# Attention value projection: the fp16 low half is formed by a TensorE accumulation and a ScalarE copy instead of a VectorE subtraction

A Trainium2 kernel in raw Bass, reviewed for correctness before it was run.

## The reference

~~~python
import numpy as np
import jax
import jax.numpy as jnp
def _softmax(x, axis=-1):
    return jax.nn.softmax(x, axis=axis)
def _gelu(x):
    return jax.nn.gelu(x, approximate=True)
def _silu(x):
    return jax.nn.silu(x)
def _sigmoid(x):
    return jax.nn.sigmoid(x)
def _layernorm(x, axis=-1, eps=1e-05):
    m = jnp.mean(x, axis=axis, keepdims=True)
    v = jnp.var(x, axis=axis, keepdims=True)
    return (x - m) / jnp.sqrt(v + eps)
def _scatter_add(tgt, idx, src, axis=0):
    return tgt.at[idx].add(src)
def _segment_sum(src, seg, n):
    return jax.ops.segment_sum(src, seg, n)
kernel_name = 'mk_hybrid_d1_jaxref_r4_5007ac'
def setup_inputs(seed: int=0):
    np.random.seed(seed)
    _w = jnp.asarray
    def _L0_attn_a_setup():
        import jax, jax.numpy as jnp
        import numpy as np
        key = jax.random.key(seed)
        k1, k2 = jax.random.split(key, 2)
        B, T, C = (8, 512, 256)
        x = jax.random.normal(k1, (B, T, C), dtype=jnp.float32)
        W = jax.random.normal(k2, (C, C), dtype=jnp.float32) * (1.0 / np.sqrt(C))
        b = jnp.zeros((C,), dtype=jnp.float32)
        return {'x': x, 'W': W, 'b': b}
    _L0_attn_a_in = _L0_attn_a_setup()
    def _L0_attn_b_setup():
        import jax, jax.numpy as jnp
        import numpy as np
        B, S, HID = (2, 1024, 256)
        NH, HD, W = (16, 64, 128)
        ROPE_THETA = 10000.0
        def _apply_rope(x):
            s, d = (x.shape[2], x.shape[3])
            pos = jnp.arange(s, dtype=jnp.float32)
            inv_freq = 1.0 / ROPE_THETA ** (jnp.arange(0, d, 2, dtype=jnp.float32) / d)
            ang = pos[:, None] * inv_freq[None, :]
            cos = jnp.tile(jnp.cos(ang), (1, 2))[None, None]
            sin = jnp.tile(jnp.sin(ang), (1, 2))[None, None]
            x1, x2 = jnp.split(x, 2, axis=-1)
            rot = jnp.concatenate([-x2, x1], axis=-1)
            return x * cos + rot * sin
        key = jax.random.key(seed)
        ks = jax.random.split(key, 9)
        sc = 0.02
        return {'hidden_states': jax.random.normal(ks[0], (B, S, HID), dtype=jnp.float32), 'Wq': jax.random.normal(ks[1], (NH * HD, HID), dtype=jnp.float32) * sc, 'bq': jnp.zeros((NH * HD,), dtype=jnp.float32), 'Wk': jax.random.normal(ks[2], (NH * HD, HID), dtype=jnp.float32) * sc, 'bk': jnp.zeros((NH * HD,), dtype=jnp.float32), 'Wv': jax.random.normal(ks[3], (NH * HD, HID), dtype=jnp.float32) * sc, 'bv': jnp.zeros((NH * HD,), dtype=jnp.float32), 'Wo': jax.random.normal(ks[4], (HID, NH * HD), dtype=jnp.float32) * sc, 'bo': jnp.zeros((HID,), dtype=jnp.float32)}
    _L0_attn_b_in = _L0_attn_b_setup()
    def _L0_ffn_setup():
        import jax, jax.numpy as jnp
        import numpy as np
        DIM = 256
        def _reference_tuple_inner(x, W_r, W_k, W_v, mu_r, mu_k):
            B, T, C = x.shape
            x_prev = jnp.concatenate([jnp.zeros((B, 1, C), x.dtype), x[:, :-1, :]], axis=1)
            xr = mu_r * x + (1.0 - mu_r) * x_prev
            xk = mu_k * x + (1.0 - mu_k) * x_prev
            r = jax.nn.sigmoid(jnp.einsum('btc,dc->btd', xr, W_r))
            k = jnp.einsum('btc,dc->btd', xk, W_k)
            k_act = jnp.square(jax.nn.relu(k))
            out = r * jnp.einsum('btc,dc->btd', k_act, W_v)
            new_state = x[:, -1, :]
            return (out, new_state)
        key = jax.random.key(seed)
        ks = jax.random.split(key, 6)
        B, T, C = (8, 512, DIM)
        x = jax.random.normal(ks[0], (B, T, C), dtype=jnp.float32)
        s = 1.0 / np.sqrt(C)
        W_r = jax.random.uniform(ks[1], (C, C), jnp.float32, -s, s)
        W_k = jax.random.uniform(ks[2], (C, C), jnp.float32, -s, s)
        W_v = jax.random.uniform(ks[3], (C, C), jnp.float32, -s, s)
        mu_r = jax.random.uniform(ks[4], (C,), jnp.float32)
        mu_k = jax.random.uniform(ks[5], (C,), jnp.float32)
        return {'x': x, 'W_r': W_r, 'W_k': W_k, 'W_v': W_v, 'mu_r': mu_r, 'mu_k': mu_k}
    _L0_ffn_in = _L0_ffn_setup()
    _d = {'L0_attn_a_x': _L0_attn_a_in['x'], 'L0_attn_a_W': _L0_attn_a_in['W'], 'L0_attn_a_b': _L0_attn_a_in['b'], 'L0_attn_b_Wq': _L0_attn_b_in['Wq'], 'L0_attn_b_bq': _L0_attn_b_in['bq'], 'L0_attn_b_Wk': _L0_attn_b_in['Wk'], 'L0_attn_b_bk': _L0_attn_b_in['bk'], 'L0_attn_b_Wv': _L0_attn_b_in['Wv'], 'L0_attn_b_bv': _L0_attn_b_in['bv'], 'L0_attn_b_Wo': _L0_attn_b_in['Wo'], 'L0_attn_b_bo': _L0_attn_b_in['bo'], 'L0_ffn_W_r': _L0_ffn_in['W_r'], 'L0_ffn_W_k': _L0_ffn_in['W_k'], 'L0_ffn_W_v': _L0_ffn_in['W_v'], 'L0_ffn_mu_r': _L0_ffn_in['mu_r'], 'L0_ffn_mu_k': _L0_ffn_in['mu_k']}
    _x0 = _d['L0_attn_a_x']
    _d['L0_attn_a_x'] = jax.random.normal(jax.random.fold_in(jax.random.key(seed), 1), (4, 2048, 256), dtype=_x0.dtype)
    del _x0
    return _d
def reference(L0_attn_a_x, L0_attn_a_W, L0_attn_a_b, L0_attn_b_Wq, L0_attn_b_bq, L0_attn_b_Wk, L0_attn_b_bk, L0_attn_b_Wv, L0_attn_b_bv, L0_attn_b_Wo, L0_attn_b_bo, L0_ffn_W_r, L0_ffn_W_k, L0_ffn_W_v, L0_ffn_mu_r, L0_ffn_mu_k):
    def _L0_attn_a_ref(x, W, b):
        import jax, jax.numpy as jnp
        import numpy as np
        v = jnp.einsum('btc,dc->btd', x, W) + b
        B, T, C = x.shape
        y = jnp.broadcast_to(v[:, 1:2, :], (B, T, C))
        return y
    def _L0_attn_b_ref(hidden_states, Wq, bq, Wk, bk, Wv, bv, Wo, bo):
        import jax, jax.numpy as jnp
        import numpy as np
        B, S, HID = (2, 1024, 256)
        NH, HD, W = (16, 64, 128)
        ROPE_THETA = 10000.0
        def _apply_rope(x):
            s, d = (x.shape[2], x.shape[3])
            pos = jnp.arange(s, dtype=jnp.float32)
            inv_freq = 1.0 / ROPE_THETA ** (jnp.arange(0, d, 2, dtype=jnp.float32) / d)
            ang = pos[:, None] * inv_freq[None, :]
            cos = jnp.tile(jnp.cos(ang), (1, 2))[None, None]
            sin = jnp.tile(jnp.sin(ang), (1, 2))[None, None]
            x1, x2 = jnp.split(x, 2, axis=-1)
            rot = jnp.concatenate([-x2, x1], axis=-1)
            return x * cos + rot * sin
        b, s, _ = hidden_states.shape
        def proj(Wm, bm):
            y = hidden_states @ Wm.T + bm
            return y.reshape(b, s, NH, HD).transpose(0, 2, 1, 3)
        q = _apply_rope(proj(Wq, bq))
        k = _apply_rope(proj(Wk, bk))
        v = proj(Wv, bv)
        nb = s // W
        qb = q.reshape(b, NH, nb, W, HD)
        kb = k.reshape(b, NH, nb, W, HD)
        vb = v.reshape(b, NH, nb, W, HD)
        zpad = jnp.zeros_like(kb[:, :, :1])
        kcat = jnp.concatenate([jnp.concatenate([zpad, kb[:, :, :-1]], axis=2), kb], axis=3)
        vcat = jnp.concatenate([jnp.concatenate([zpad, vb[:, :, :-1]], axis=2), vb], axis=3)
        scale = 1.0 / jnp.sqrt(jnp.asarray(HD, dtype=q.dtype))
        scores = jnp.einsum('bhnqd,bhnkd->bhnqk', qb, kcat) * scale
        qi = jnp.arange(W)[:, None]
        kj = jnp.arange(2 * W)[None, :]
        band = (kj >= qi) & (kj <= qi + W)
        nidx = jnp.arange(nb)[:, None, None]
        valid = band[None] & ((nidx > 0) | (kj[None] >= W))
        scores = jnp.where(valid[None, None], scores, jnp.asarray(-1e+30, scores.dtype))
        attn = jax.nn.softmax(scores, axis=-1)
        ctx = jnp.einsum('bhnqk,bhnkd->bhnqd', attn, vcat)
        merged = ctx.reshape(b, NH, s, HD).transpose(0, 2, 1, 3).reshape(b, s, NH * HD)
        return merged @ Wo.T + bo
    def _L0_ffn_ref(x, W_r, W_k, W_v, mu_r, mu_k):
        import jax, jax.numpy as jnp
        import numpy as np
        DIM = 256
        def _reference_tuple_inner(x, W_r, W_k, W_v, mu_r, mu_k):
            B, T, C = x.shape
            x_prev = jnp.concatenate([jnp.zeros((B, 1, C), x.dtype), x[:, :-1, :]], axis=1)
            xr = mu_r * x + (1.0 - mu_r) * x_prev
            xk = mu_k * x + (1.0 - mu_k) * x_prev
            r = jax.nn.sigmoid(jnp.einsum('btc,dc->btd', xr, W_r))
            k = jnp.einsum('btc,dc->btd', xk, W_k)
            k_act = jnp.square(jax.nn.relu(k))
            out = r * jnp.einsum('btc,dc->btd', k_act, W_v)
            new_state = x[:, -1, :]
            return (out, new_state)
        return _reference_tuple_inner(x, W_r, W_k, W_v, mu_r, mu_k)[0]
    x = L0_attn_a_x
    x = x + _L0_attn_a_ref(_layernorm(x, axis=-1), L0_attn_a_W, L0_attn_a_b)
    x = x + _L0_ffn_ref(_layernorm(x, axis=-1), L0_ffn_W_r, L0_ffn_W_k, L0_ffn_W_v, L0_ffn_mu_r, L0_ffn_mu_k)
    x = x + _L0_attn_b_ref(_layernorm(x, axis=-1), L0_attn_b_Wq, L0_attn_b_bq, L0_attn_b_Wk, L0_attn_b_bk, L0_attn_b_Wv, L0_attn_b_bv, L0_attn_b_Wo, L0_attn_b_bo)
    x = x + _L0_ffn_ref(_layernorm(x, axis=-1), L0_ffn_W_r, L0_ffn_W_k, L0_ffn_W_v, L0_ffn_mu_r, L0_ffn_mu_k)
    return x
_drawn_inputs = setup_inputs
def setup_inputs(seed=0):
    import zlib
    import numpy as np
    out = dict(_drawn_inputs(seed))
    spreads = {'L0_attn_a_b': (0.0, 0.1),
     'L0_attn_b_bq': (0.0, 0.8),
     'L0_attn_b_bk': (0.0, 0.8),
     'L0_attn_b_bv': (0.0, 0.1),
     'L0_attn_b_bo': (0.0, 0.1)}
    factors = {'L0_attn_b_Wq': 8.0, 'L0_attn_b_Wk': 8.0, 'L0_ffn_mu_r': 5.47}
    for name, (base, spread) in spreads.items():
        noise = np.random.default_rng([zlib.crc32(name.encode()), seed]).standard_normal(out[name].shape)
        drawn = base * np.exp(spread * noise) if base else spread * noise
        out[name] = jnp.asarray(drawn.astype(out[name].dtype))
    for name, factor in factors.items():
        out[name] = (out[name] * factor).astype(out[name].dtype)
    return out
~~~

## The kernel before

This version passed the check below.

Parts that the change does not touch are left out, as marked.

~~~python
from collections import namedtuple
from contextlib import ExitStack
import concourse.bass as bass
import numpy as np
from concourse import mybir
F32 = mybir.dt.float32
F32R = mybir.dt.float32r
F16 = mybir.dt.float16
BF16 = mybir.dt.bfloat16
U32 = mybir.dt.uint32
U8 = mybir.dt.uint8
ALU = mybir.AluOpType
ACT = mybir.ActivationFunctionType
AX = mybir.AxisListType
P = 128
BATCH, SEQ, C = 4, 2048, 256
NBLK = BATCH * SEQ // P
BPB = SEQ // P
CK = C // P
EPS = 1e-5
HEADS, HD = 16, 64
QKV = HEADS * HD
GROUP = 4
NG = HEADS // GROUP
SCALE = 1.0 / float(np.sqrt(HD))
MASKED = -1e30
W_TOP = 2.0**4
O_TOP = 2.0**10
S_LEAST = 2.0**-16
O_LEAST = 2.0**-40
BIAS_SHARE = 2.0**-8
EXPONENT = 0x7F800000
class Need:
    def __init__(self, eng):
        self.eng = eng
    def __call__(self, sem, count):
        if not isinstance(count, int) or count > 0:
            self.eng.wait_ge(sem, count)
def identity(nc, pool, tile, made, n=1):
    nc.gpsimd.memset(tile[:, :], 0.0).then_inc(made, 1)
    pool.wait_ge(made, n)
    nc.gpsimd.affine_select(out=tile[:, :], in_=tile[:, :], compare_op=ALU.not_equal, fill=1.0,
                            base=0, pattern=[[-1, P]], channel_multiplier=1).then_inc(made, 1)
FfnStage = namedtuple("FfnStage", "sync gpsimd vector scalar tensor power eps zero ready moved stores CHUNKS SLOTS "
                      "VALUED valued mix_made low_made r_done relu_made act_made gated_made x_made")
AttentionStage = namedtuple("AttentionStage", "sync gpsimd vector scalar tensor STEPS XT_ALL PT_ALL v_done v_low stored "
                            "xt_in q_roped s_done p_low pt_in top_made ctx_made x_made RB")
PREPARED = {"raw": 0, "w_h": 32768, "w_l": 45056, "wo_h": 57344, "wo_l": 61440}
F = 65536
D = F + 118912
PREPARED["w_all"] = D
FIRST = {"x": F, "xn": F + 24576, "behind": F + 32768, "mix": F + 49184, "mix_h": F + 57376, "mix_l0": F + 73760,
         "mix_l1": F + 81952, "relu": F + 90144, "va": F + 90144, "act": F + 94240, "gate": F + 102432,
         "gated": F + 110624, "wa": D, "ba": D + 2048, "w_raw": D + 3072, "vb": D + 7168}
ATTENTION = {"xt": F, "ctx": F + 8192, "x_ln": F + 16384, "x_halves": F + 20480, "qt": F + 24576, "k_by": F + 32768,
             "q_by": F + 40960, "k_first": F + 49184, "q_first": F + 51232, "bv_wide": F + 49184, "x_res": F + 53280,
             "kt": F + 57376, "prob": F + 69664, "v_h": F + 77856, "v_l": F + 84096, "halves": F + 90240,
             "pt": F + 106624, "c_halves": F + 114816, "tables": D, "masks": D + 8192, "rows": D + 10240,
             "bias_parts": D + 10496, "out_bias": D + 11008}
SECOND = {"x": PREPARED["w_h"], "xn": F, "mix": F + 16384, "mix_l1": F + 24576, "behind": F + 32768,
          "mix_h": F + 57376, "relu": F + 73760, "mix_l0": D, "act": F + 90240, "gate": F + 98432,
          "gated": PREPARED["raw"]}
ARENA = D + 12032
def placed(offsets, low):
    return {name: low + offset for name, offset in offsets.items()}
def ffn_constants(nc, stack):
    def sb(what, shape, dt=F32):
        return stack.enter_context(nc.sbuf_tensor(f"ffn_{what}", shape, dt))
    return (sb("w_h", [P, 2, CK, C], F32R), sb("w_l", [P, 2, CK, C], F32R), sb("w_v", [P, CK, C]),
            sb("mu", [P, 2, CK]), sb("mu_rest", [P, 2, CK]), sb("ident", [P, P]))
def ffn_stage(nc, stack, name, x_in, x_out, tiles, place, banks, first=None, weights=None, value=None, side=None,
              past=None):
    CB = 4
    N = CB * P
    CHUNKS = NBLK // CB
    CPB = CHUNKS // BATCH
    SLOTS = 6
    AHEAD = 4
    R, K = 0, 1
    HIGH, LOW = 0, 1
    TERMS = ((HIGH, HIGH), (LOW, HIGH), (HIGH, LOW))
    MATRIX_NTH = {K: 0, R: 1}
    T_NTH = (1, 0)
    BEHIND_LAST = (3, 1)
    MIXED_LAST = (2, 3)
    if value is not None:
        MIX_NTH = {(R, 0): 0, (K, 1): 1, (K, 0): 2, (R, 1): 3}
        MIX_LAST = {K: 2, R: 3}
        K_NTH, R_NTH = (1, 0), (0, 1)
    else:
        MIX_NTH = {(K, 1): 0, (K, 0): 1, (R, 0): 2, (R, 1): 3}
        MIX_LAST = {K: 1, R: 3}
        K_NTH, R_NTH = (0, 1), (1, 0)
    VALUED = 2 * CHUNKS
    def sem(what):
        return stack.enter_context(nc.semaphore(f"{name}_{what}"))
    def sb(what, shape, dt=F32):
        if what in place:
            return nc.alloc_sbuf_tensor_at(f"{name}_{what}", shape, dt, offset=place[what])
        return stack.enter_context(nc.sbuf_tensor(f"{name}_{what}", shape, dt))
# ... lines 101 to 132 left out
    WR, WK = range(2)
# ... lines 134 to 160 left out
    READY = 3 if weights is None else 5
# ... lines 162 to 230 left out
    def gpsimd(pool):
# ... lines 232 to 258 left out
        def take(c, h):
            if real(c):
# ... lines 261 to 263 left out
                nc.gpsimd.tensor_tensor(x[:, c % SLOTS, 2 * h:2 * h + 2, :], x[:, c % SLOTS, 2 * h:2 * h + 2, :], row,
                                        ALU.add).then_inc(valued, 1)
        def step(c):
            if value is not None:
# ... lines 268 to 277 left out
    def vector(dve):
# ... lines 279 to 296 left out
        def weights_low():
            dve.wait_ge(w_high, 1)
            nc.vector.tensor_tensor(w_l[:, :, :, :], w_raw[:, :, :, :], w_h[:, :, :, :].bitcast(F32),
                                    ALU.subtract).then_inc(w_low, 1)
        def moments(c):
            if real(c):
                if value is not None:
                    dve.wait_ge(valued, done(c, 1, 2))
                else:
                    dve.wait_ge(moved[c % SLOTS], loads(c))
# ... lines 307 to 333 left out
        def low_of(c, m):
            if real(c):
# ... lines 336 to 341 left out
                nc.vector.tensor_tensor(mix_l[c % 2][:, m, :, :], mix[:, m, :, :],
                                        mix_h[:, c % 2, m, :, :].bitcast(F32),
                                        ALU.subtract).then_inc(low_made, 1)
        def gate_value(c, h):
            if real(c):
# ... lines 347 to 393 left out
    def scalar(act_e):
        need = Need(act_e)
        def edge(c):
            if real(c) and c % 2 == 0:
# ... lines 398 to 400 left out
                if c % CPB == 0:
                    act_e.wait_ge(first.ready if first is not None else ready, 3)
                    nc.scalar.activation(behind[:, :, :, 0:1], zero[:, :, :, :], ACT.Copy).then_inc(edge_made, 1)
                else:
                    act_e.wait_ge(behind_made, done(c - 1, 3, 4))
                    nc.scalar.activation(behind[:, :, :, 0:1], behind[:, :, :, 2 * N:2 * N + 1],
                                         ACT.Copy).then_inc(edge_made, 1)
        if value is not None:
            act_e.dma_start(wa[:, :, :], value_wt.rearrange("(k p) c -> p k c", p=P)).then_inc(wa_in, 16)
# ... lines 410 to 413 left out
        if value is not None:
            edge(0)
            act_e.wait_ge(va_t, 1)
            nc.scalar.activation(mix[:, 0, :, :].rearrange("p k (b t) -> p k b t", b=BATCH),
                                 t_ps[:, :, 0:BATCH].unsqueeze(3).broadcast_to([P, CK, BATCH, P]),
                                 ACT.Copy).then_inc(va_xt, 1)
        if weights is not None:
            act_e.wait_ge(w_in, 32)
            nc.scalar.activation(w_h[:, :, :, :], w_raw[:, :, :, :], ACT.Copy).then_inc(w_high, 1)
        if weights is not None:
            act_e.wait_ge(rest_made, 1)
# ... lines 425 to 435 left out
        def high_of(c, m):
            if real(c):
                act_e.wait_ge(mix_made, done(c, MIX_LAST[m], 4))
                need((r_done, k_done)[m], done(c - 2, 1, 2))
                if past is not None and c == 0:
                    act_e.wait_ge(past.s_done, 2 * past.STEPS)
                    act_e.wait_ge(past.p_low, 4 * past.STEPS)
                nc.scalar.activation(mix_h[:, c % 2, m, :, :], mix[:, m, :, :], ACT.Copy).then_inc(high_made, 1)
        def normalize(c, part):
            if real(c):
# ... lines 446 to 460 left out
        def square_of(c, m):
            if real(c):
                act_e.wait_ge(relu_made, keyed(c, m))
                need(v_done, in_turn(c - 2, 1))
                if past is not None and c == 0:
                    for r in range(2):
                        act_e.wait_ge(past.pt_in[r], past.PT_ALL)
                nc.scalar.activation(act[:, c % 2, m, :], relu[:, m, :], ACT.Square).then_inc(act_made, 1)
        def sigmoid_of(c, h):
            if real(c):
# ... lines 471 to 531 left out
        return step, early, opening
    def tensor(pe):
        need = Need(pe)
        w_parts = (w_h, w_l)
# ... lines 536 to 550 left out
        def transposes(c, k):
            if real(c):
                if past is not None and c == 0:
                    pe.wait_ge(past.v_low[0], past.STEPS)
                pe.wait_ge(xn_made, 2 * (c + 1))
                need(mix_made, done(c - 1, MIXED_LAST[k], 4))
# ... lines 557 to 589 left out
        def values(c, h):
            if real(c):
                pe.wait_ge(act_made, in_turn(c, 1))
                need(gated_made, in_turn(c - 1, h))
                if past is not None and c == 0:
# ... lines 595 to 638 left out
class Prepared:
    QN, KN, VN, ON = range(4)
    def __init__(self, nc, stack, place, wq_t, wk_t, wv_t, wo_t, bq, bk):
        def sb(what, shape, dt=F32):
            if what in place:
                return nc.alloc_sbuf_tensor_at(f"pre_{what}", shape, dt, offset=place[what])
            return stack.enter_context(nc.sbuf_tensor(f"pre_{what}", shape, dt))
        def sem(what):
            return stack.enter_context(nc.semaphore(f"pre_{what}"))
# ... lines 648 to 664 left out
        self.spill = nc.dram_tensor("w_max_of_partitions", (P, 4), F32, kind="Internal").ap()
# ... lines 666 to 673 left out
    MAX_AT = (1, 2, 3, 4)
    SPILL_AT, SCALE_AT = 4, 6
    CAST_AT = (7, 9, 11, 13)
# ... lines 677 to 696 left out
    def vector(self, dve, c):
# ... lines 698 to 703 left out
        if c == self.MAX_AT[-1]:
            nc.vector.tensor_reduce(self.b_max[:, :], self.bias[:, :, :], AX.X, ALU.max,
                                    apply_absolute_value=True).then_inc(self.chain, 1)
            dve.wait_ge(self.chain, 1)
            nc.vector.scalar_tensor_tensor(self.w_max[:, 0:2], self.b_max[:, :], BIAS_SHARE, self.w_max[:, 0:2],
# ... lines 709 to 729 left out
        if c - 1 in self.CAST_AT:
# ... lines 731 to 733 left out
            nc.vector.scalar_tensor_tensor(low, raw, w_up_of(self, n), high, ALU.mult,
                                           ALU.subtract).then_inc(self.w_low, 1)
    def scalar(self, act, c):
        if c in self.CAST_AT:
            n = self.CAST_AT.index(c)
            high, low, raw = self.target(n)
            act.wait_ge(self.w_upped, 1)
            self.nc.scalar.activation(high, raw, ACT.Copy, scale=w_up_of(self, n)).then_inc(self.w_high, 1)
def w_up_of(prepared, n):
    return prepared.w_up[:, n:n + 1]
def attention_stage(nc, stack, x_in, x_out, place, banks, pre, past, bv, bo, cos, sin):
    SB = 4
    NS = NBLK // SB
    SPB = SEQ // (SB * P)
    STEPS = NS * NG
    WCOLS = QKV // P
    VE = HD + 1
    HI, LO = 0, 1
    TERMS = ((HI, HI), (HI, LO), (LO, HI))
    QC, KC, VC = 0, QKV, 2 * QKV
    SLOTS = NG + 2 * SB
    HB = 4
    RB = 4
    def sem(what):
        return stack.enter_context(nc.semaphore(f"at_{what}"))
    def sb(what, shape, dt=F32):
        if what in place:
            return nc.alloc_sbuf_tensor_at(f"at_{what}", shape, dt, offset=place[what])
        return stack.enter_context(nc.sbuf_tensor(f"at_{what}", shape, dt))
    w = (pre.w_h, pre.w_l)
    wo = (pre.wo_h, pre.wo_l)
    bias = pre.bias
    ct = pre.raw[:, :, :].rearrange("p a b -> p (a b)").bitcast(F16).rearrange(
        "p (r g e b a t) -> p r g e b a t", r=2, g=NG, e=2, b=SB, a=2)
    bv_cols = sb("bv_cols", [P, WCOLS])
    out_bias = sb("out_bias", [P, C])
    masks = sb("masks", [P, 2 * P])
    rows = sb("rows", [P, P], BF16)
    bias_parts = sb("bias_parts", [P, C], BF16)
    tables = sb("tables", [P, 2, 2, SB * P])
    x_ln = sb("x_ln", [P, SB, C])
    stats = sb("stats", [P, SB, 6])
    mv = sb("mv", [P, SB, 2])
    veps = sb("veps", [P, SB])
    rstd = sb("rstd", [P, SB])
    shift = sb("shift", [P, SB])
    power = sb("power", [P, SB])
    eps = sb("eps", [P, SB])
    x_halves = sb("x_halves", [P, 2, SB, C], F16)
    xt = sb("xt", [P, 2, 2, SB, CK, P], F16)
# ... lines 784 to 818 left out
    xt_in = [sem("xt_in0"), sem("xt_in1")]
    k_done = [sem("k_first_done"), sem("k_second_done")]
    q_done = [sem("q_first_done"), sem("q_second_done")]
    v_done = [sem("v_first_done"), sem("v_second_done")]
    k_copied = sem("k_copied")
    q_copied = sem("q_copied")
    k_made = [sem(f"k_product{n}") for n in range(4)]
    q_made = [sem(f"q_product{n}") for n in range(4)]
    k_roped = [sem("k_first_roped"), sem("k_second_roped")]
    q_roped = [sem("q_first_roped"), sem("q_second_roped")]
    k_carried = sem("k_carried")
    v_high = [sem("v_first_high"), sem("v_second_high")]
    v_low = [sem("v_first_low"), sem("v_second_low")]
    s_done = sem("s_done")
    top_made = sem("top_made")
    p_made = sem("p_made")
    p_high = sem("p_high")
    p_low = sem("p_low")
    pt_in = [sem("pt_in0"), sem("pt_in1")]
    pv_done = sem("pv_done")
    inv_made = sem("inv_made")
    ctx_made = sem("ctx_made")
    ct_high = sem("ct_high")
    ct_low = sem("ct_low")
    ct_in = sem("ct_in")
    o_done = sem("o_done")
    x_made = sem("x_made")
    MASKS_MADE, MADE = 5, 6
    OUT_BIAS_MADE = 11
    def step(t):
        return 0 <= t < STEPS
    def big(S):
        return 0 <= S < NS
    def turned(n):
        return 16 * (n // 2 + 1)
    def xt_ready(S):
        return 16 * (S // 2 + 1)
    def tab_ready(S):
        return 32 * (S // 2 + 1)
    def alone(t, b):
# ... lines 859 to 871 left out
    def carried(t):
        return sum(1 for before in range(t + 1) if before // NG % SPB != SPB - 1)
    def valued(t, b):
        return 3 * (t % 2) + b if b < SB - 1 else 6 + t % 6
    def pair_of(t, half):
        first, second = valued(t, 2 * half), valued(t, 2 * half + 1)
        return slice(first, second + 1, second - first)
    def own(t, b):
        return NG + SB * (t % 2) + b
    def sync(sp):
        need = Need(sp)
        def turn_p(t, b):
            if step(t):
# ... lines 885 to 887 left out
                if n < 2:
                    sp.wait_ge(past.x_made, 2 * past.CHUNKS)
                sp.dma_start(turned_of(n, alone(t, b)), halves_of(n, alone(t, b)).rearrange("p e h k -> p (e h k)"),
                             transpose=True).then_inc(pt_in[n % 2], 16)
        def turn_context(t):
            if step(t):
                sp.wait_ge(ct_low, t + 1)
                need(o_done, SB * (t // NG - 1))
                sp.dma_start(ct[:, t // NG % 2, t % NG, :, :, :, :].rearrange("p e b a t -> p (e b a) t"),
                             c_halves[:, :, :, :].rearrange("p e b c -> p (e b c)"),
                             transpose=True).then_inc(ct_in, 16)
        def turn_x(S):
            if big(S):
# ... lines 901 to 904 left out
                sp.dma_start(xt[:, S % 2, :, :, :, :].rearrange("p e b k t -> p (e b k) t"),
                             x_halves[:, :, :, :].rearrange("p e b c -> p (e b c)"),
                             transpose=True).then_inc(xt_in[S % 2], 16)
        def load_x(S):
            if big(S):
# ... lines 910 to 914 left out
        def load_tables(S):
            if big(S):
# ... lines 917 to 920 left out
                for e, table in enumerate((cos, sin)):
                    sp.dma_start(tables[:, S % 2, e, :], table[:, at:at + SB * P]).then_inc(tab_in[S % 2], 16)
        def load_residual(i):
            if step(i):
                need(stored[i % RB], 16 * (i // RB))
                if i < RB:
                    sp.wait_ge(past.low_made, 2 * past.CHUNKS)
                sp.dma_start(x_res[:, i % RB, :], x_in[:, i, :]).then_inc(res_in[i % RB], 16)
        def store(i):
# ... lines 930 to 932 left out
        def opening():
            sp.wait_ge(past.valued, past.VALUED)
            load_x(0)
            load_tables(0)
# ... lines 937 to 954 left out
    def gpsimd(pool):
# ... lines 956 to 972 left out
        def key(t, half):
            if step(t):
# ... lines 975 to 978 left out
                nc.gpsimd.tensor_tensor(kt[:, half, own(t, 0):own(t, 0) + SB, :].rearrange("p s t -> p (s t)"),
                                        k_by[:, 2 * half, :], k_by[:, 2 * half + 1, :],
                                        (ALU.subtract, ALU.add)[half]).then_inc(k_roped[half], 1)
        def query(t, half):
            if step(t):
# ... lines 984 to 986 left out
                nc.gpsimd.tensor_tensor(qt[:, t % 2, half, :], q_by[:, 2 * half, :], q_by[:, 2 * half + 1, :],
                                        (ALU.subtract, ALU.add)[half]).then_inc(q_roped[half], 1)
        def inverse_std(S):
            if big(S):
# ... lines 991 to 998 left out
        def context_low(t):
            if step(t):
                pool.wait_ge(ct_high, t + 1)
                nc.gpsimd.tensor_tensor(c_halves[:, 1, :, :], ctx[:, t % 2, :, :], c_halves[:, 0, :, :],
                                        ALU.subtract).then_inc(ct_low, 1)
        def opening():
            nc.gpsimd.memset(power[:, :], -0.5)
            nc.gpsimd.memset(eps[:, :], EPS).then_inc(made, 1)
            pool.wait_ge(past.valued, past.VALUED)
            nc.gpsimd.memset(masks[:, :], 0.0).then_inc(made, 1)
            nc.gpsimd.memset(rows[:, :], 0.0).then_inc(made, 1)
            pool.wait_ge(made, 3)
            beyond = dict(compare_op=ALU.is_ge, fill=MASKED, base=0, pattern=[[1, P]], channel_multiplier=-1)
            until = dict(compare_op=ALU.is_ge, fill=MASKED, base=0, pattern=[[-1, P]], channel_multiplier=1)
            for half, rule in enumerate((beyond, until)):
                part = masks[:, half * P:(half + 1) * P]
                nc.gpsimd.affine_select(out=part, in_=part, **rule).then_inc(made, 1)
        def first_std():
            inverse_std(0)
        def set_ones():
            pool.wait_ge(past.r_done, 2 * past.CHUNKS)
            nc.gpsimd.memset(v_h[:, :, :, HD:VE], 1.0).then_inc(made, 1)
        def at_step(t):
            S, g = divmod(t, NG)
            after_p_low(t - 1, 3)
            context_low(t - 2)
            key_product(t + 1, 0)
            key_product(t + 1, 3)
            after_p_low(t, 0)
            key(t + 1, 1)
# ... lines 1029 to 1037 left out
    def vector(dve):
        need = Need(dve)
        def tops(t, b):
            if step(t):
# ... lines 1042 to 1044 left out
                if n < 2:
                    dve.wait_ge(past.r_done, 2 * past.CHUNKS)
                low = keys_from(t, b)
                for h in range(GROUP):
# ... lines 1049 to 1052 left out
                last.then_inc(top_made, 1)
        def p_low_of(t, b):
            if step(t):
                n = 4 * t + b
                dve.wait_ge(p_high, n + 1)
                parts = halves_of(n, alone(t, b))
                nc.vector.tensor_tensor(parts[:, 1, :, :], prob[:, n % 2, :, keys_from(t, b):2 * P], parts[:, 0, :, :],
                                        ALU.subtract).then_inc(p_low, 1)
        def context(t, b):
            if step(t):
                n = 4 * t + b
                dve.wait_ge(pv_done, n + 1)
                src = c_ps[:, 0:GROUP * VE].rearrange("p (h d) -> p h d", d=VE)
                nc.vector.reciprocal(inv[:, :, :], src[:, :, HD:VE]).then_inc(inv_made, 1)
                dve.wait_ge(inv_made, n + 1)
                need(ct_low, t - 1)
# ... lines 1069 to 1090 left out
                                               ALU.mult).then_inc(shift_made, 1)
        def x_low_of(S):
            if big(S):
                dve.wait_ge(x_high, S + 1)
                nc.vector.tensor_tensor(x_halves[:, 1, :, :], x_ln[:, :, :], x_halves[:, 0, :, :],
                                        ALU.subtract).then_inc(x_low, 1)
        def residual(i):
            if step(i):
                dve.wait_ge(o_done, i + 1)
                dve.wait_ge(res_in[i % RB], 16 * (i // RB + 1))
                nc.vector.scalar_tensor_tensor(x_res[:, i % RB, :], out_bank(i)[:, 0:C], pre.o_down[:, :],
                                               x_res[:, i % RB, :], ALU.mult, ALU.add).then_inc(x_made, 1)
        def v_low_of(t, half):
            if step(t):
                dve.wait_ge(v_high[half], t + 1)
                if t < 2:
                    dve.wait_ge(past.act_made, 2 * past.CHUNKS)
                at = pair_of(t, half)
                nc.vector.tensor_tensor(v_l[:, at, :, :],
                                        pr_ps[:, half, :].rearrange("p (b h d) -> p b h d", b=2, d=HD),
                                        v_h[:, at, :, 0:HD], ALU.subtract).then_inc(v_low[half], 1)
        def key_product(t, n):
            if step(t):
                r, g = t // NG % 2, t % NG
                dve.wait_ge(tab_in[r], tab_ready(t // NG))
                dve.wait_ge(k_done[1], t + 1)
                need(k_roped[n // 2], t)
                nc.vector.scalar_tensor_tensor(k_by[:, n, :], pr_ps[:, 1, :], bias[:, 1, 2 * g + 1:2 * g + 2],
                                               tables[:, r, n % 2, :], ALU.add, ALU.mult).then_inc(k_made[n], 1)
        def query_product(t, n):
            if step(t):
                r, g = t // NG % 2, t % NG
                dve.wait_ge(tab_in[r], tab_ready(t // NG))
                dve.wait_ge(q_done[1], t + 1)
                need(q_roped[n // 2], t)
                nc.vector.scalar_tensor_tensor(q_by[:, n, :], pr_ps[:, 1, :], bias[:, 0, 2 * g + 1:2 * g + 2],
                                               tables[:, r, n % 2, :], ALU.add, ALU.mult).then_inc(q_made[n], 1)
        def first_moments():
            moments(0, 0)
# ... lines 1130 to 1134 left out
        def wide_bias():
            dve.wait_ge(const_in, 32)
            dve.wait_ge(past.low_made, 2 * past.CHUNKS)
            nc.vector.tensor_copy(bv_wide[:, :, :], bv_cols[:, :].unsqueeze(2).broadcast_to([P, WCOLS, P]))\
                .then_inc(bv_made, 1)
        def output_bias():
# ... lines 1141 to 1148 left out
            nc.vector.tensor_tensor(out_bias[:, :], out_bias[:, :], bias_parts[:, :],
                                    ALU.subtract).then_inc(out_bias_made, 1)
            dve.wait_ge(out_bias_made, 4)
            nc.vector.tensor_copy(bias_parts[32:64, :], out_bias[32:64, :]).then_inc(out_bias_made, 1)
            nc.vector.tensor_copy(bias_parts[64:P, :], out_bias[64:P, :]).then_inc(out_bias_made, 1)
            dve.wait_ge(out_bias_made, 6)
            nc.vector.tensor_tensor(out_bias[64:P, :], out_bias[64:P, :], bias_parts[64:P, :],
                                    ALU.subtract).then_inc(out_bias_made, 1)
            dve.wait_ge(out_bias_made, 7)
            nc.vector.tensor_copy(bias_parts[64:P, :], out_bias[64:P, :]).then_inc(out_bias_made, 1)
            dve.wait_ge(made, MASKS_MADE)
            for n in range(3):
                nc.vector.memset(rows[32 * n:32 * n + 1, :], 1.0).then_inc(out_bias_made, 1)
        def at_step(t):
            S, g = divmod(t, NG)
# ... lines 1164 to 1166 left out
            context(t - 1, 1)
            query_product(t + 1, 1)
            p_low_of(t, 0)
            if g == 1 and S > -2:
                moments(S + 2, 0)
            tops(t, 2)
            context(t - 1, 2)
            p_low_of(t, 1)
            if g == 3 and S > -2:
                moments(S + 2, 1)
            tops(t, 3)
            context(t - 1, 3)
            v_low_of(t + 1, 1)
            if g == 3 and S > -2:
                shift_of(S + 2)
            residual(t - 5)
            v_low_of(t + 1, 0)
            context(t, 0)
            key_product(t + 2, 1)
            key_product(t + 2, 2)
            p_low_of(t, 2)
            if g == 3 and S > -2:
                x_low_of(S + 2)
            p_low_of(t, 3)
        def last_step(next_moments, next_shift):
            t = STEPS - 1
            tops(t, 0)
            tops(t, 1)
            context(t - 1, 1)
            p_low_of(t, 0)
            tops(t, 2)
            context(t - 1, 2)
            p_low_of(t, 1)
# ... lines 1200 to 1212 left out
    def scalar(act):
        need = Need(act)
        def exponentials(t, b):
            if step(t):
                n = 4 * t + b
                act.wait_ge(top_made, n + 1)
                for h in range(GROUP):
                    at = prob[:, n % 2, h, keys_from(t, b):2 * P]
                    last = nc.scalar.activation(at, at, ACT.Exp, bias=top[:, n % 2, h:h + 1], scale=-1.0)
                last.then_inc(p_made, 1)
        def p_high_of(t, b):
            if step(t):
                n = 4 * t + b
                act.wait_ge(p_made, n + 1)
                need(pt_in[n % 2], turned(n - HB))
                nc.scalar.activation(halves_of(n, alone(t, b))[:, 0, :, :], prob[:, n % 2, :, keys_from(t, b):2 * P],
                                     ACT.Copy).then_inc(p_high, 1)
        def v_high_of(t, half):
            if step(t):
                act.wait_ge(v_done[half], t + 1)
                need(pv_done, 4 * t - 4)
                at = pair_of(t, half)
                nc.scalar.activation(v_h[:, at, :, 0:HD],
                                     pr_ps[:, half, :].rearrange("p (b h d) -> p b h d", b=2, d=HD),
                                     ACT.Copy).then_inc(v_high[half], 1)
        def carry_keys(t):
            if step(t) and carried(t) > carried(t - 1):
                act.wait_ge(k_roped[0], t + 1)
                act.wait_ge(k_roped[1], t + 1)
                act.wait_ge(s_done, 2 * t + 1)
                nc.scalar.activation(kt[:, :, t % NG, :], kt[:, :, own(t, SB - 1), :], ACT.Copy)\
                    .then_inc(k_carried, 1)
        def context_high(t):
            if step(t):
                act.wait_ge(ctx_made, 4 * t + 4)
                if t == 0:
                    act.wait_ge(past.x_made, 2 * past.CHUNKS)
                need(ct_in, 16 * t)
                nc.scalar.activation(c_halves[:, 0, :, :], ctx[:, t % 2, :, :], ACT.Copy).then_inc(ct_high, 1)
        def key_copy(t):
            if step(t):
                g = t % NG
                act.wait_ge(k_done[0], t + 1)
                need(k_made[0], t)
                need(k_made[3], t)
                nc.scalar.activation(k_first[:, :], pr_ps[:, 0, :], ACT.Identity,
                                     bias=bias[:, 1, 2 * g:2 * g + 1]).then_inc(k_copied, 1)
        def query_copy(t):
            if step(t):
                g = t % NG
                act.wait_ge(q_done[0], t + 1)
                need(q_made[0], t)
                need(q_made[3], t)
                nc.scalar.activation(q_first[:, :], pr_ps[:, 0, :], ACT.Identity,
                                     bias=bias[:, 0, 2 * g:2 * g + 1]).then_inc(q_copied, 1)
        def normalize(S):
            if big(S):
                act.wait_ge(shift_made, S + 1)
                for blk in range(SB):
                    last = nc.scalar.activation(x_ln[:, blk, :], x_ln[:, blk, :], ACT.Identity,
                                                bias=shift[:, blk:blk + 1], scale=rstd[:, blk:blk + 1])
                last.then_inc(xn_made, 1)
        def x_high_of(S):
            if big(S):
                act.wait_ge(xn_made, S + 1)
                need(xt_in[(S - 1) % 2], xt_ready(S - 1))
                if S == 0:
                    act.wait_ge(past.moved[5], past.stores(11))
                nc.scalar.activation(x_halves[:, 0, :, :], x_ln[:, :, :], ACT.Copy).then_inc(x_high, 1)
        def first_rows():
            normalize(0)
            x_high_of(0)
        def at_step(t):
            S, g = divmod(t, NG)
            exponentials(t, 0)
            p_high_of(t, 0)
            query_copy(t + 1)
            carry_keys(t - 1)
            exponentials(t, 1)
            p_high_of(t, 1)
            exponentials(t, 2)
            p_high_of(t, 2)
            v_high_of(t + 1, 1)
            v_high_of(t + 1, 0)
            exponentials(t, 3)
            if g == 3 and S > -2:
                normalize(S + 2)
            if g == 3 and S > -2:
                x_high_of(S + 2)
            p_high_of(t, 3)
            context_high(t - 1)
            key_copy(t + 2)
        return first_rows, context_high, at_step
    def tensor(pe):
        need = Need(pe)
        def bias_product():
            pe.wait_ge(bv_made, 1)
            pe.wait_ge(past.relu_made, 2 * past.CHUNKS)
            for a in range(WCOLS):
                last = nc.tensor.matmul(c_ps[:, 0:C], bv_wide[:, a, :], pre.raw[:, 3, a * C:(a + 1) * C],
                                        start=a == 0, stop=a == WCOLS - 1)
            last.then_inc(ob_done, 1)
            pe.wait_ge(past.mix_made, 4 * past.CHUNKS)
            pe.wait_ge(pre.w_low, 4)
        def project(r, col, half, done):
# ... lines 1318 to 1324 left out
        def values(t, half):
            if step(t):
                r, g = t // NG % 2, t % NG
                if half == 0:
                    pe.wait_ge(q_copied, t + 1)
                else:
                    pe.wait_ge(q_made[1], t + 1)
                    pe.wait_ge(q_made[2], t + 1)
                for blk in range(2):
                    for n, (xp, wp) in enumerate(TERMS):
                        for k in range(CK):
                            last = nc.tensor.matmul(
                                pr_ps[:, half, blk * 2 * P:(blk + 1) * 2 * P], xt[:, r, xp, 2 * half + blk, k, :],
                                w[wp][:, k, VC + g * 2 * P:VC + (g + 1) * 2 * P],
                                start=n == 0 and k == 0, stop=n == 2 and k == CK - 1)
                last.then_inc(v_done[half], 1)
        def keys_of(t, half):
            if step(t):
                r = t // NG % 2
                pe.wait_ge(xt_in[r], xt_ready(t // NG))
                need(v_low[half], t)
                project(r, KC + t % NG * 2 * P, half, k_done[half])
        def queries_of(t, half):
            if step(t):
                r = t // NG % 2
                if half == 0:
                    pe.wait_ge(k_copied, t + 1)
                else:
                    pe.wait_ge(k_made[1], t + 1)
                    pe.wait_ge(k_made[2], t + 1)
                project(r, QC + t % NG * 2 * P, half, q_done[half])
        def values_product(t, b):
            if step(t):
                n = 4 * t + b
                pe.wait_ge(pt_in[n % 2], turned(n))
                pe.wait_ge(v_low[0], t + 1)
                pe.wait_ge(v_low[1], t + 1)
                need(ctx_made, n)
                if n == 0:
# ... lines 1364 to 1390 left out
        def scores(t, duo):
            if step(t):
# ... lines 1393 to 1397 left out
                if t == 0:
                    pe.wait_ge(made, MADE)
                    pe.wait_ge(past.gated_made, 2 * past.CHUNKS)
                if duo == 0:
                    need(k_carried, carried(t - 4))
# ... lines 1403 to 1415 left out
                                .rearrange("p (s t) -> p s t", t=P),
                                qt[rows_of, par, half, b * P:(b + 1) * P], keys, start=half == 0, stop=half == 1)
                last.then_inc(s_done, 1)
        def at_step(t):
            queries_of(t + 1, 1)
            queries_of(t + 1, 0)
            scores(t, 1)
            values_product(t - 1, 2)
            values(t + 1, 0)
            values(t + 1, 1)
            values_product(t - 1, 3)
            output(t - 5)
            values_product(t, 0)
            keys_of(t + 2, 1)
            scores(t + 1, 0)
            keys_of(t + 2, 0)
            values_product(t, 1)
        def last_step():
            t = STEPS - 1
            scores(t, 1)
            values_product(t - 1, 2)
            values_product(t - 1, 3)
            values_product(t, 0)
            output(t - 5)
            values_product(t, 1)
# ... lines 1441 to 1444 left out
    return AttentionStage(sync=sync, gpsimd=gpsimd, vector=vector, scalar=scalar, tensor=tensor, STEPS=STEPS,
                 XT_ALL=xt_ready(NS - 1), PT_ALL=turned(4 * STEPS - 1), v_done=v_done, v_low=v_low, stored=stored,
                 xt_in=xt_in, q_roped=q_roped, s_done=s_done, p_low=p_low, pt_in=pt_in, top_made=top_made,
                 ctx_made=ctx_made, x_made=x_made, RB=RB)
def build(nc, x, wa_t, ba, wq_t, bq, wk_t, bk, wv_t, bv, wo_t, bo, wr_t, wkk_t, wvv_t, mu_r, mu_k, cos, sin, out):
    x1 = nc.dram_tensor("x_after_ffn", (P, NBLK, C), F32, kind="Internal").ap()
    x2 = nc.dram_tensor("x_after_attention", (P, NBLK, C), F32, kind="Internal").ap()
    with ExitStack() as stack:
        tiles = ffn_constants(nc, stack)
        arena = stack.enter_context(nc.sbuf_tensor("arena", [P, ARENA], U8))
        low = nc.sbuf_base - ARENA
        bank = stack.enter_context(nc.psum_tensor("banks", [P, 8, 512], F32))
# ... lines 1457 to 1464 left out
        END = ffn1.CHUNKS + 3
        LAST = attn.STEPS + 6
# ... lines 1467 to 1549 left out
        @block.scalar
        def _(act):
            f1, _, _ = ffn1.scalar(act)
            first_rows, context_high, at = attn.scalar(act)
# ... lines 1554 to 1580 left out
def rope_tables():
    freq = (1.0 / np.power(np.float32(10000.0), np.arange(0, HD, 2, dtype=np.float32) / np.float32(HD))).astype(np.float32)
    angle = np.arange(SEQ, dtype=np.float32)[:, None] * freq[None, :]
    lay = lambda a: np.ascontiguousarray(np.tile(a.astype(np.float32).T, (GROUP, 1)))
# ... lines 1585 to 1587 left out
def kernel(**inputs):
# ... lines 1589 to 1607 left out
    args = [nc.dram_tensor(f"in_{n}", v.shape, _mybir.dt.from_np(v.dtype), kind="ExternalInput").ap()
            for n, v in arrays.items()]
    out = nc.dram_tensor("out_x", (P, NBLK, C), _mybir.dt.float32, kind="ExternalOutput").ap()
# ... lines 1611 to 1615 left out
~~~

## The change

The value rows are kept as two fp16 halves, and the low half `v - v_h` used to be a VectorE subtract that read PSUM. The change adds a negated fp16 identity, `neg_eye`, and has TensorE accumulate `-v_h` onto the projection still held in `pr_ps`. ScalarE then copies the remainder out as `v_l`. This takes two PSUM-source instructions per step off VectorE, so `p_low_of(t, 2)` can also move ahead of the key products.

~~~diff
--- before.py
+++ after.py
@@ -54,9 +54,9 @@
          "gated": F + 110624, "wa": D, "ba": D + 2048, "w_raw": D + 3072, "vb": D + 7168}
 ATTENTION = {"xt": F, "ctx": F + 8192, "x_ln": F + 16384, "x_halves": F + 20480, "qt": F + 24576, "k_by": F + 32768,
              "q_by": F + 40960, "k_first": F + 49184, "q_first": F + 51232, "bv_wide": F + 49184, "x_res": F + 53280,
              "kt": F + 57376, "prob": F + 69664, "v_h": F + 77856, "v_l": F + 84096, "halves": F + 90240,
-             "pt": F + 106624, "c_halves": F + 114816, "tables": D, "masks": D + 8192, "rows": D + 10240,
+             "pt": F + 106624, "c_halves": F + 114816, "tables": D, "masks": D + 8192, "neg_eye": D + 9216, "rows": D + 10240,
              "bias_parts": D + 10496, "out_bias": D + 11008}
 SECOND = {"x": PREPARED["w_h"], "xn": F, "mix": F + 16384, "mix_l1": F + 24576, "behind": F + 32768,
           "mix_h": F + 57376, "relu": F + 73760, "mix_l0": D, "act": F + 90240, "gate": F + 98432,
           "gated": PREPARED["raw"]}
@@ -767,8 +767,9 @@
         "p (r g e b a t) -> p r g e b a t", r=2, g=NG, e=2, b=SB, a=2)
     bv_cols = sb("bv_cols", [P, WCOLS])
     out_bias = sb("out_bias", [P, C])
     masks = sb("masks", [P, 2 * P])
+    neg_eye = sb("neg_eye", [P, P], F16)
     rows = sb("rows", [P, P], BF16)
     bias_parts = sb("bias_parts", [P, C], BF16)
     tables = sb("tables", [P, 2, 2, SB * P])
     x_ln = sb("x_ln", [P, SB, C])
@@ -827,8 +828,9 @@
     k_roped = [sem("k_first_roped"), sem("k_second_roped")]
     q_roped = [sem("q_first_roped"), sem("q_second_roped")]
     k_carried = sem("k_carried")
     v_high = [sem("v_first_high"), sem("v_second_high")]
+    v_rest = [sem("v_first_rest"), sem("v_second_rest")]
     v_low = [sem("v_first_low"), sem("v_second_low")]
     s_done = sem("s_done")
     top_made = sem("top_made")
     p_made = sem("p_made")
@@ -842,9 +844,9 @@
     ct_low = sem("ct_low")
     ct_in = sem("ct_in")
     o_done = sem("o_done")
     x_made = sem("x_made")
-    MASKS_MADE, MADE = 5, 6
+    MASKS_MADE, EYE_MADE, MADE = 5, 7, 8
     OUT_BIAS_MADE = 11
     def step(t):
         return 0 <= t < STEPS
     def big(S):
@@ -1012,8 +1014,12 @@
             until = dict(compare_op=ALU.is_ge, fill=MASKED, base=0, pattern=[[-1, P]], channel_multiplier=1)
             for half, rule in enumerate((beyond, until)):
                 part = masks[:, half * P:(half + 1) * P]
                 nc.gpsimd.affine_select(out=part, in_=part, **rule).then_inc(made, 1)
+            nc.gpsimd.memset(neg_eye[:, :], 0.0).then_inc(made, 1)
+            pool.wait_ge(made, EYE_MADE - 1)
+            nc.gpsimd.affine_select(out=neg_eye[:, :], in_=neg_eye[:, :], compare_op=ALU.not_equal, fill=-1.0, base=0,
+                                    pattern=[[-1, P]], channel_multiplier=1).then_inc(made, 1)
         def first_std():
             inverse_std(0)
         def set_ones():
             pool.wait_ge(past.r_done, 2 * past.CHUNKS)
@@ -1099,17 +1105,8 @@
                 dve.wait_ge(o_done, i + 1)
                 dve.wait_ge(res_in[i % RB], 16 * (i // RB + 1))
                 nc.vector.scalar_tensor_tensor(x_res[:, i % RB, :], out_bank(i)[:, 0:C], pre.o_down[:, :],
                                                x_res[:, i % RB, :], ALU.mult, ALU.add).then_inc(x_made, 1)
-        def v_low_of(t, half):
-            if step(t):
-                dve.wait_ge(v_high[half], t + 1)
-                if t < 2:
-                    dve.wait_ge(past.act_made, 2 * past.CHUNKS)
-                at = pair_of(t, half)
-                nc.vector.tensor_tensor(v_l[:, at, :, :],
-                                        pr_ps[:, half, :].rearrange("p (b h d) -> p b h d", b=2, d=HD),
-                                        v_h[:, at, :, 0:HD], ALU.subtract).then_inc(v_low[half], 1)
         def key_product(t, n):
             if step(t):
                 r, g = t // NG % 2, t % NG
                 dve.wait_ge(tab_in[r], tab_ready(t // NG))
@@ -1175,17 +1172,15 @@
             if g == 3 and S > -2:
                 moments(S + 2, 1)
             tops(t, 3)
             context(t - 1, 3)
-            v_low_of(t + 1, 1)
             if g == 3 and S > -2:
                 shift_of(S + 2)
             residual(t - 5)
-            v_low_of(t + 1, 0)
             context(t, 0)
+            p_low_of(t, 2)
             key_product(t + 2, 1)
             key_product(t + 2, 2)
-            p_low_of(t, 2)
             if g == 3 and S > -2:
                 x_low_of(S + 2)
             p_low_of(t, 3)
         def last_step(next_moments, next_shift):
@@ -1234,8 +1229,16 @@
                 at = pair_of(t, half)
                 nc.scalar.activation(v_h[:, at, :, 0:HD],
                                      pr_ps[:, half, :].rearrange("p (b h d) -> p b h d", b=2, d=HD),
                                      ACT.Copy).then_inc(v_high[half], 1)
+        def v_low_of(t, half):
+            if step(t):
+                act.wait_ge(v_rest[half], t + 1)
+                if t < 2:
+                    act.wait_ge(past.act_made, 2 * past.CHUNKS)
+                nc.scalar.activation(v_l[:, pair_of(t, half), :, :],
+                                     pr_ps[:, half, :].rearrange("p (b h d) -> p b h d", b=2, d=HD),
+                                     ACT.Copy).then_inc(v_low[half], 1)
         def carry_keys(t):
             if step(t) and carried(t) > carried(t - 1):
                 act.wait_ge(k_roped[0], t + 1)
                 act.wait_ge(k_roped[1], t + 1)
@@ -1294,8 +1297,10 @@
             p_high_of(t, 2)
             v_high_of(t + 1, 1)
             v_high_of(t + 1, 0)
             exponentials(t, 3)
+            v_low_of(t + 1, 1)
+            v_low_of(t + 1, 0)
             if g == 3 and S > -2:
                 normalize(S + 2)
             if g == 3 and S > -2:
                 x_high_of(S + 2)
@@ -1335,10 +1340,21 @@
                         for k in range(CK):
                             last = nc.tensor.matmul(
                                 pr_ps[:, half, blk * 2 * P:(blk + 1) * 2 * P], xt[:, r, xp, 2 * half + blk, k, :],
                                 w[wp][:, k, VC + g * 2 * P:VC + (g + 1) * 2 * P],
-                                start=n == 0 and k == 0, stop=n == 2 and k == CK - 1)
+                                start=blk == 0 and n == 0 and k == 0, stop=False, skip_group_check=True)
                 last.then_inc(v_done[half], 1)
+        def values_rest(t, half):
+            if step(t):
+                pe.wait_ge(v_high[half], t + 1)
+                if t == 0:
+                    pe.wait_ge(made, EYE_MADE)
+                for blk in range(2):
+                    last = nc.tensor.matmul(
+                        pr_ps[:, half, blk * 2 * P:(blk + 1) * 2 * P].rearrange("p (h d) -> p h d", d=HD),
+                        neg_eye[:, :], v_h[:, valued(t, 2 * half + blk), :, 0:HD], start=False, stop=blk == 1,
+                        skip_group_check=True)
+                last.then_inc(v_rest[half], 1)
         def keys_of(t, half):
             if step(t):
                 r = t // NG % 2
                 pe.wait_ge(xt_in[r], xt_ready(t // NG))
@@ -1424,8 +1440,10 @@
             values(t + 1, 0)
             values(t + 1, 1)
             values_product(t - 1, 3)
             output(t - 5)
+            values_rest(t + 1, 1)
+            values_rest(t + 1, 0)
             values_product(t, 0)
             keys_of(t + 2, 1)
             scores(t + 1, 0)
             keys_of(t + 2, 0)
~~~

## The check

The check is the build for the chip, then a run in the instruction-level simulator with its race detector on. The run must end, and the outputs must be finite and agree with the reference within bounds. The ways it can end:

A. it passes
B. a data race: two accesses to the same memory (SBUF, PSUM or DRAM) that nothing orders, a PSUM bank conflict among them
C. a semaphore race: a wait that different increments can meet, or an increment or clear that is not ordered with a wait and can change what the wait sees
D. deadlock or hang: instructions wait on each other for ever, whether the build finds the cycle, the simulator stops, or the run times out
E. NaN or inf turns up in an output or on the way
F. wrong values: finite, but they differ from the reference by more than the check allows
G. a read of memory that was never written or still holds another tile's data, or an access out of bounds
H. the build refuses the kernel: no space, an operand or instruction that the hardware rules do not allow, or a check of the builder such as low-precision accumulation
I. the chip stops the program with an error

## The review, before the run

**Written-bits in the two `pr_ps` banks (least trusted).** Each `pr_ps[:, half, :]` is one 512-column bank holding two 256-column blocks. `values` now sets `start` only for `blk == 0 and n == 0 and k == 0`. The Trainium skill's page "PSUM — Partial Sum Buffer" says a first matmul clears the bits of its whole 2 KiB bank over the quadrants it writes. All outputs here cover 128 partitions, so block 1's first matmul finds clear bits and overwrites stale query results. Both blocks then have set bits, and `values_rest` with `start=False` adds.

The old per-block `start` would have cleared block 0's bits, and the change avoids that. Between `values(t + 1, ·)` and `values_rest(t + 1, ·)` TensorE runs only `values_product` (in `c_ps`) and `output` (in `out_bank`). Old VectorE reads of `pr_ps` after `output` show that `out_bank` is not a `pr_ps` bank. `v_high_of` reads an open group. The page allows a synchronised read there, and `skip_group_check=True` covers the simulator's group rule.

**Order on each bank.** The chain runs as follows:
- `values` increments `v_done`, and `v_high_of` on ScalarE increments `v_high`.
- `values_rest` waits `v_high[half] >= t + 1` and increments `v_rest`.
- `v_low_of` on ScalarE increments `v_low`, and `keys_of` does `need(v_low[half], t)`.

No two engines share a bank unordered. The next stage's `past.v_low[0]` wait still covers half 1, because ScalarE issues half 1 first.

**Shapes and values.** `valued(t, 2 * half + blk)` names the same slots as `pair_of`. The output is `[128, 4, 64]` and the moving operand `[128, 4, 64]` with row pitch 65, both operands fp16, N = 256. Multiplying by -1 and 0 is exact, and `v - fp16(v)` is exact in fp32, so `v_l` matches the old value. Column 64 (the ones) is not read.

**`neg_eye` memory.** `masks` ends at D+9216; `neg_eye` takes 256 bytes there, and `rows` starts at D+10240. It lies over the first stage's `vb`, behind the same `past.valued` wait as `masks`. `SECOND` reaches only D+8192.

**Counts on `made`.** The increments are eps 1, masks 2, rows 3, two selects 5, memset 6, select 7, `set_ones` 8. These match `MASKS_MADE, EYE_MADE, MADE = 5, 7, 8` and the wait on 6 between memset and select. All increments come from GpSimd in order.

**Reuse of `v_h` and `v_l`.** `v_high_of(t)` still waits `need(pv_done, 4 * t - 4)`, so products through step t-2 are done. ScalarE issues `v_low_of(t)` after that. Slots `3 * (t % 2) + b` repeat after 2 steps. Slots `6 + t % 6` repeat after 6 and are last used after 4. `values_product` waits on both `v_low` semaphores, and these now imply `v_high` through `v_rest`.

**Waits VectorE no longer makes.** It loses `v_high` and `past.act_made`. Its writes to `halves`, over the old `relu` and `act`, still follow `p_high`, which ScalarE issues after its squares. `prob` and `top` reuse goes through `p_low` and `p_high`.

**Deadlock.** At step t, ScalarE blocks on `v_rest(t + 1)`. TensorE reaches it after `values_product(t - 1, 3)`, which needs `context(t - 1, 2)` and hence `tops(t, 2)`, and after `output(t - 5)`. `output(t - 5)` needs context halves up to step t-2, whose high part ScalarE made in step t-1.

`values_rest` needs `v_high`, which precedes the blocked ScalarE instruction. What follows the block (`normalize(S + 2)` and `x_high_of(S + 2)` at `g == 3`, then `p_high_of(t, 3)`, `context_high(t - 1)`, `key_copy(t + 2)`) feeds only later work. In the old code `p_low(t, 3)` already stood behind `values_product(t, 0)`, which follows `output(t - 5)`, so the order in the sync queue gains no new cycle. The `past.act_made` wait is met by ScalarE's own increments; it would hang only if first-stage squares were issued later, which the staged order makes unlikely.

**Ends of the loop.** `step(t)` guards every new call, and `last_step` never called `values`. Two more semaphores are unlikely to exceed the limit.

Chances: A 0.86, B 0.03, C 0.01, D 0.03, E 0.01, F 0.03, G 0.01, H 0.02, I 0.00.

Forecast: A.

## The result

The version passed the check. It also gave the right result on a Trainium2 chip.

## Which parts matter

Each of these was run through the same check:

- the change without its part at lines 1016 to 1111 (from `def first_std():`) of the kernel before: deadlocked ("DeadlockException: Deadlock detected! / simulate(): machine quiescent with 9 timeline(s) still parked — deadlock: /   core 0 I-11973: parked on SemWait { wait: SyncWait { sync_type: semaphore, id: 203, ant_name: Some("at_v_second_rest"), wait_mode: sem_ge_imm, wait_value: Some(1), wait_reg: None }, receive_overhead_ns: 4 }")
- the change without its part at lines 1238 to 1298 (from `def carry_keys(t):`) of the kernel before: deadlocked ("DeadlockException: Deadlock detected! / simulate(): machine quiescent with 17 timeline(s) still parked — deadlock: /   core 0 I-11987: parked on SemWait { wait: SyncWait { sync_type: semaphore, id: 179, ant_name: Some("at_k_first_done"), wait_mode: sem_ge_imm, wait_value: Some(2), wait_reg: None }, receive_overhead_ns: 4 }")
- the change without its part at lines 1339 to 1428 (from `start=n == 0 and k == 0, stop=n == 2 and k == CK - 1)`) of the kernel before: deadlocked ("DeadlockException: Deadlock detected! / simulate(): machine quiescent with 17 timeline(s) still parked — deadlock: /   core 0 I-11978: parked on SemWait { wait: SyncWait { sync_type: semaphore, id: 203, ant_name: Some("at_v_second_rest"), wait_mode: sem_ge_imm, wait_value: Some(1), wait_reg: None }, receive_overhead_ns: 4 }")

## Why

**Written bits in `pr_ps`.** Each `pr_ps[:, half, :]` is one 512-column bank with two 256-column blocks. `start=blk == 0 and n == 0 and k == 0` clears the bank's bits once per half. Block 1's first matmul then finds clear bits and overwrites the old query product. Its later matmuls add, and no later `start` touches block 0's bits. When `values_rest` runs with `start=False`, all 512 columns are set, so `-v_h` is added to `v`.

A small slip is the old flag, `start=n == 0 and k == 0`. By the Trainium skill's "PSUM — Partial Sum Buffer", block 1's start would then clear the whole bank's bits, block 0's columns included. `values_rest` would overwrite block 0 with `-v_h`, so the two halves would cancel and the values would be wrong with no error (not run).

**Order in one bank.** TensorE fills the bank and raises `v_done`. ScalarE reads it in `v_high_of` and raises `v_high`. TensorE waits `pe.wait_ge(v_high[half], t + 1)`, adds, and raises `v_rest`. ScalarE waits `act.wait_ge(v_rest[half], t + 1)`, copies, and raises `v_low`. `keys_of` waits `need(v_low[half], t)` before the bank is refilled. Through the value step the bank therefore has one user at a time.

**Counts on `made`.** The increments are: `eps` 1, `masks` 2, `rows` 3, selects 4 and 5, the memset of `neg_eye` 6, its select 7, `set_ones` 8. They match `MASKS_MADE, EYE_MADE, MADE = 5, 7, 8`.

The run without lines 1016 to 1111 fits this. The count then stops at 6. In TensorE's order `values_rest(0, 1)` comes with `pe.wait_ge(made, EYE_MADE)`, which needs 7. In ScalarE's order `v_low_of(0, 1)` follows `v_high_of(0, 1)` and waits for `at_v_second_rest` to reach 1, as reported. TensorE holds that increment behind a count that never comes.

**The handover.** Without lines 1339 to 1428, `values_rest` is gone and nothing raises `v_rest`. ScalarE's `v_low_of(0, 1)` parks on `at_v_second_rest` at 1, as reported.

Without lines 1238 to 1298, nothing raises `v_low`. In TensorE's step -1, `keys_of(1, 1)` stands before `keys_of(1, 0)` and waits for `v_low[1]` at 1. ScalarE's `key_copy(1)`, last in its own step -1, waits for `k_done[0]` at 2. That is the reported `at_k_first_done` with value 2, so ScalarE waits on TensorE, and TensorE on an increment that no code makes.

**No cycle in the whole version.** In step t, `values_rest(t + 1, ·)` stands behind `values_product(t - 1, 3)` and `output(t - 5)`. So far as the printed code shows, the ScalarE work that these need is issued before `v_low_of(t + 1, 1)`; the bodies of `output` and of the sync queue's steps are left out. `p_high_of(t, 3)` and `context_high(t - 1)`, issued after it, feed later work. The finished run agrees.

**Reuse and numbers.** `v_l` slots are safe because `v_low_of` comes, through `v_rest` and `v_high`, after `need(pv_done, 4 * t - 4)`. `neg_eye` holds only 0 and -1, so its products are exact. It takes 256 bytes at D+9216, between the end of `masks` and `rows` at D+10240.

**Not settled.** All three partial runs end in deadlock. They show that the parts must stay together, but they do not isolate the `start` flag, the `skip_group_check` arguments, the single waits or the moved `p_low_of(t, 2)`. The third run also restored the old `start` flag and dropped `skip_group_check`, but together with `values_rest`; no run above varied any of these alone. Nothing shown gives a time for either version.

## On a chip

A simulator pass alone leaves open whether silicon keeps the written bits of the two blocks as the simulator does, and whether ScalarE and TensorE ever meet in one bank × quadrant at real timings. The PSUM skill page supports the bit rule and the bank rule as measured on trn2, and this version is reported to have given the right result on a Trainium2 chip. That is evidence on those points for the reported run only; speed rests on nothing shown.

## The review in hindsight

The forecast was right. The deciding step was the one on written bits: "block 1's first matmul finds clear bits and overwrites stale query results. Both blocks then have set bits, and `values_rest` with `start=False` adds." The count on `made` up to 8 was the second support, and the first partial run agrees with it: take the two new increments away and the wait for 7 is never met.

One argument was narrower than written. "Old VectorE reads of `pr_ps` after `output` show that `out_bank` is not a `pr_ps` bank" holds for half 0 only, since the old `v_low_of(t + 1, 0)` came after `residual(t - 5)`, which waits on `o_done`. The old `v_low_of(t + 1, 1)` came before `residual(t - 5)`. For that bank the support is that the earlier version passed with the race detector on. The conclusion stands.

The remark that the `past.act_made` wait "would hang only if first-stage squares were issued later" was left at "unlikely". The finished run closes it.

## What to carry to other kernels

When a later matmul is to add to a block of a PSUM bank after another block's start in the same bank and quadrants, count the starts per bank and not per block: on trn2 a start clears the written bits of the whole 2 KiB bank over the quadrants it writes. When a step moves to another engine, follow the new semaphore from producer to consumer and on to the refill of the bank. Recount every shared counter that gained increments; here, leaving out any one of the three parts that were tried ended in a deadlock.
